# A change to a kernel

A Trainium2 kernel in Tile for eight cores. Each change is traced through the code before it is run; then its result is given, and at the end why.

## The inputs

From the reference program:

~~~python
kernel_name = 'mk_seq_postln_d1_jaxref_r8_c61703'
_drawn_inputs = setup_float32
def setup_float32(seed: int=0):
    np.random.seed(seed)
    _w = jnp.asarray
    def _L0_attn_setup():
        import jax, jax.numpy as jnp
        import numpy as np
        D_MODEL = 256
        N_HEADS = 16
        HEAD_DIM = D_MODEL // N_HEADS
        ROPE_THETA = 10000.0
        BATCH = 2
        SEQ_LEN = 256
        def _apply_rope(x):
            S = x.shape[2]
            inv_freq = 1.0 / ROPE_THETA ** (jnp.arange(0, HEAD_DIM, 2, dtype=jnp.float32) / HEAD_DIM)
            t = jnp.arange(S, dtype=jnp.float32)
            freqs = jnp.outer(t, inv_freq)
            cos = jnp.cos(freqs)
            sin = jnp.sin(freqs)
            x1 = x[..., 0::2]
            x2 = x[..., 1::2]
            rot = jnp.stack([x1 * cos - x2 * sin, x1 * sin + x2 * cos], axis=-1)
            return rot.reshape(x.shape)
        key = jax.random.key(0)
        ks = jax.random.split(key, 5)
        scale = 1.0 / np.sqrt(D_MODEL)
        x = jax.random.normal(ks[0], (BATCH, SEQ_LEN, D_MODEL), dtype=jnp.float32)
        Wq = jax.random.normal(ks[1], (D_MODEL, D_MODEL), dtype=jnp.float32) * scale
        Wk = jax.random.normal(ks[2], (D_MODEL, D_MODEL), dtype=jnp.float32) * scale
        Wv = jax.random.normal(ks[3], (D_MODEL, D_MODEL), dtype=jnp.float32) * scale
        Wo = jax.random.normal(ks[4], (D_MODEL, D_MODEL), dtype=jnp.float32) * scale
        return {'x': x, 'Wq': Wq, 'Wk': Wk, 'Wv': Wv, 'Wo': Wo}
    _L0_attn_in = _L0_attn_setup()
    def _L0_ffn_setup():
        import jax, jax.numpy as jnp
        import numpy as np
        def _sparsify_2to4(h):
            B, S, I = h.shape
            g = h.reshape(B, S, I // 4, 4)
            a = jnp.abs(g)
            _, idx = jax.lax.top_k(a, 2)
            pos = jnp.arange(4)
            mask = (pos == idx[..., 0:1]) | (pos == idx[..., 1:2])
            return (g * mask.astype(g.dtype)).reshape(B, S, I)
        key = jax.random.key(0)
        k1, k2, k3, k4 = jax.random.split(key, 4)
        B, S, H, I = (4, 256, 256, 1024)
        x = jax.random.normal(k1, (B, S, H), dtype=jnp.float32)
        w_gate = jax.random.normal(k2, (H, I), dtype=jnp.float32) / np.sqrt(H)
        w_up = jax.random.normal(k3, (H, I), dtype=jnp.float32) / np.sqrt(H)
        w_down = jax.random.normal(k4, (I, H), dtype=jnp.float32) / np.sqrt(I)
        return {'x': x, 'w_gate': w_gate, 'w_up': w_up, 'w_down': w_down}
    _L0_ffn_in = _L0_ffn_setup()
    _d = {'L0_attn_x': _L0_attn_in['x'], 'L0_attn_Wq': _L0_attn_in['Wq'], 'L0_attn_Wk': _L0_attn_in['Wk'], 'L0_attn_Wv': _L0_attn_in['Wv'], 'L0_attn_Wo': _L0_attn_in['Wo'], 'L0_ffn_w_gate': _L0_ffn_in['w_gate'], 'L0_ffn_w_up': _L0_ffn_in['w_up'], 'L0_ffn_w_down': _L0_ffn_in['w_down']}
    _x0 = _d['L0_attn_x']
    _d['L0_attn_x'] = jax.random.normal(jax.random.fold_in(jax.random.key(0), 1), (8, 512, 256), dtype=_x0.dtype)
    del _x0
    return _d
def setup_float32(seed=0):
    import zlib
    import numpy as np
    out = dict(_drawn_inputs(seed))
    spreads = {}
    factors = {}
    for name, (base, spread) in spreads.items():
        noise = np.random.default_rng([zlib.crc32(name.encode()), seed]).standard_normal(out[name].shape)
        drawn = base * np.exp(spread * noise) if base else spread * noise
        out[name] = jnp.asarray(drawn.astype(out[name].dtype))
    for name, factor in factors.items():
        out[name] = (out[name] * factor).astype(out[name].dtype)
    return out
def setup_inputs():
    return {k: jnp.asarray(v).astype(jnp.bfloat16) for k, v in setup_float32(0).items()}
~~~

## The kernel

This version passes the check below.

~~~python
import contextlib
import re
import ml_dtypes
import numpy as np
import concourse.bass as bass
from concourse import mybir
from concourse.kernels.custom_comms import collective
from concourse.libnrt import CoreAddress, get_dma_mask_from_physical, logical_to_physical_core_id
BF = mybir.dt.bfloat16
F32 = mybir.dt.float32
U16 = mybir.dt.uint16
U32 = mybir.dt.uint32
ALU = mybir.AluOpType
ACT = mybir.ActivationFunctionType
S, D, NH, HD, I = 512, 256, 16, 16, 1024
NB = 4
P = 128
RLO, RHI = 1e-30, 1e20
def input_shard_spec():
    return {"L0_attn_x": (("core_a", "core_b", "hbm"), None, None)}
def _tables():
    inv = 1.0 / 10000.0 ** (np.arange(0, HD, 2, dtype=np.float64) / HD)
    ang = np.arange(S, dtype=np.float64)[None, :] * inv[:, None]
    cos = np.repeat(np.cos(ang), 2, axis=0)
    sin = np.repeat(np.sin(ang), 2, axis=0)
    rope = np.tile(np.concatenate([cos, sin], 0), (4, 1))
    d = np.zeros((32, 32))
    for j in range(8):
        e, o = 2 * j, 2 * j + 1
        for src, v in [(e, 1.0), (16 + o, -1.0)]:
            d[src, e] += v
            d[src, 16 + o] -= v
        for src, v in [(16 + e, 1.0), (o, 1.0)]:
            d[src, o] += v
            d[src, 16 + e] += v
    dd = np.kron(np.eye(4), d)
    return np.concatenate([dd, rope], 1).astype(ml_dtypes.bfloat16)
class Op:
    def __init__(self, name, eng, fn, deps, uses, at):
        self.name, self.eng, self.fn, self.deps, self.uses, self.at = name, eng, fn, deps, uses, at
        self.prio = 0.0
class Plan:
    HOP = 190.0
    SAME = {"PE": 0.0, "ACT": 100.0, "DVE": 60.0, "POOL": 100.0, "IN": 0.0}
    def __init__(self, singles, pairs):
        self.ops, self.by = [], {}
        self.free = {"one": list(singles), "pair": list(pairs)}
        self.jobs = {}
        self.bank = {}
    STAGES = (
        (r"(x\d|id|wk|wq|tab|wv|xr|wo|wg|wu|wd|w.T\d?)$", None, -9.0),
        (r"(tx|xT)(\d)$", 2, -2.0),
        (r"(kp|qp|k2|kx|kd|qx)(\d)$", 2, -1.2),
        (r"(vp|va)(\d)$", 2, -1.1),
        (r"(s|e|m|m0|m1|pv)(\d)_\d_\d$", 2, -0.7),
        (r"(rec|at|ta|aT|z|x1|tb|x1T)(\d)$", 2, -0.5),
        (r"(bs|ba|ve|nb|rs)a(\d)$", 2, -0.5),
        (r"(g|u|th|t1|sg|us|h)(\d)_\d$", 2, 0.3),
        (r"(a|mx|mn|c|wa|wb|dd|e|ka|kb|hk)(\d)[pq]?(_\d)?$", 2, 0.6),
        (r"(za|zd|own)(\d)$", 2, 1.4),
        (r"(bs|ba|ve|nb|rs)f(\d)$", 2, 1.4),
    )
    def level(self, name):
        for pat, grp, lv in self.STAGES:
            m = re.match(pat, name)
            if m:
                return lv + (int(m.group(grp)) if grp else 0)
        return -9.0
    def given(self, name, at):
        self.op(name, {"IN": 0.0}, None, [], at=at)
    def job(self, name, kind="one"):
        self.jobs[name] = kind
    def op(self, name, eng, fn, deps, uses=(), at=0.0):
        o = Op(name, eng, fn, [self.by[d] for d in deps], list(uses), at)
        assert name not in self.by, name
        self.by[name] = o
        self.ops.append(o)
    def solve(self):
        for o in self.ops:
            o.prio = 0.0
        for o in reversed(self.ops):
            o.prio += min(o.eng.values())
            for d in o.deps:
                d.prio = max(d.prio, o.prio + self.HOP)
        for o in self.ops:
            o.prio -= 1e6 * self.level(o.name)
        users = {j: sum(j in o.uses for o in self.ops) for j in self.jobs}
        left = set(self.ops)
        end, on, order = {}, {}, []
        busy = dict.fromkeys(self.SAME, 0.0)
        freed = []
        t = 0.0
        while left:
            for e in [x for x in freed if x[0] <= t]:
                freed.remove(e)
                self.free[self.jobs[e[1]]].append(self.bank[e[1]])
            nxt = []
            started = False
            for o in sorted(left, key=lambda o: -o.prio):
                if any(d in left for d in o.deps):
                    continue
                want = [j for j in o.uses if j not in self.bank]
                best = None
                for e, dur in o.eng.items():
                    if e == "POOL" and re.match("[kq]x|h\\d", o.name):
                        continue
                    r = o.at
                    for d in o.deps:
                        r = max(r, end[d] + (self.SAME[e] if on[d] == e else 0.0 if on[d] == "IN" else self.HOP))
                    s = max(r, busy[e])
                    if best is None or s + dur < best[1]:
                        best = (s, s + dur, e)
                s, f, e = best
                if s > t:
                    nxt.append(s)
                    continue
                if any(len(self.free[self.jobs[j]]) < sum(self.jobs[k] == self.jobs[j] for k in want) for j in want):
                    continue
                for j in want:
                    self.bank[j] = self.free[self.jobs[j]].pop(0)
                left.discard(o)
                end[o], on[o] = t + o.eng[e], e
                if e != "IN":
                    busy[e] = end[o]
                order.append((t, len(order), o, e))
                for j in o.uses:
                    users[j] -= 1
                    if users[j] == 0:
                        freed.append((max(end[q] for q in end if j in q.uses) + self.HOP, j))
                started = True
            if started:
                continue
            nxt += [x[0] for x in freed if x[0] > t]
            nxt = [x for x in nxt if x > t]
            assert nxt, ("stuck", [o.name for o in left])
            t = min(nxt)
        self.order = [(o, e) for _, _, o, e in sorted(order, key=lambda x: (x[0], x[1])) if o.fn and e != "IN"]
        self.span = max(end.values())
def kernel(tc, ins, outs):
    nc = tc.nc
    x, out = ins["L0_attn_x"], outs[0]
    ENG = {"PE": nc.tensor, "ACT": nc.scalar, "DVE": nc.vector, "POOL": nc.gpsimd}
    T = mybir.EngineType
    ALL = {T.PE, T.Activation, T.DVE, T.Pool}
    with contextlib.ExitStack() as st:
        sb = st.enter_context(tc.sbuf_pool(name="sb", bufs=1))
        pm = st.enter_context(tc.psum_pool(name="pm", bufs=1))
        def tile(name, shape, dt=BF):
            return sb.tile([P] + shape, dt, name=name)
        ones = [pm.tile([P, 512], F32, name="one%d" % k) for k in range(4)]
        pairs = [pm.tile([P, 2, 512], F32, name="pair%d" % k) for k in range(2)]
        plan = Plan(ones, pairs)
        tab = nc.inline_tensor(_tables(), name="tabs")
        consts, idt, ngt = tile("consts", [640]), tile("idt", [P]), tile("ngt", [P])
        dmat, rope, ident, neg = consts[:, 0:128], consts[:, 128:640], idt[:], ngt[:]
        xs = tile("xs", [NB, D])
        w = {n: tile("w" + n, [2, D]) for n in "qkvo"}
        wg, wu, wd = tile("wg", [2, I]), tile("wu", [2, I]), tile("wd", [2, 4, D + 2])
        def rows(nm):
            return ins["L0_" + nm][:, :].rearrange("(b p) d -> p b d", p=P)
        warm = tile("warm", [S])
        nc.vector.memset(warm[:].bitcast(U32), 0)
        nc.vector.memset(ident, 1.0)
        nc.vector.memset(neg, 0.0)
        nc.gpsimd.affine_select(out=ident, in_=ident, pattern=[[-1, P]], compare_op=ALU.is_equal, fill=0.0, base=0, channel_multiplier=1)
        nc.gpsimd.affine_select(out=neg, in_=neg, pattern=[[1, P]], compare_op=ALU.is_ge, fill=-1e30, base=0, channel_multiplier=-1)
        nc.sync.dma_start(w["k"][:], rows("attn_Wk"))
        nc.scalar.dma_start(xs[:, 0], x[0, 0:P, :])
        nc.sync.dma_start(w["q"][:], rows("attn_Wq"))
        nc.scalar.dma_start(consts[:], tab[:, :])
        nc.sync.dma_start(w["v"][:], rows("attn_Wv"))
        for b in range(1, NB):
            nc.sync.dma_start(xs[:, b], x[0, b * P : (b + 1) * P, :])
        nc.sync.dma_start(w["o"][:], rows("attn_Wo"))
        for t, nm in ((wg, "gate"), (wu, "up")):
            for b in range(2):
                nc.sync.dma_start(t[:, b], ins["L0_ffn_w_" + nm][b * P : (b + 1) * P, :])
        for a in range(2):
            nc.sync.dma_start(wd[:, a, :, 0:D], ins["L0_ffn_w_down"][a * 4 * P : (a + 1) * 4 * P, :].rearrange("(j r) h -> j r h", r=4))
        for n, at in (("warm", 580), ("x0", 3000), ("id", 1350), ("neg", 1600), ("wk", 2750), ("wq", 3600), ("tab", 4100), ("wv", 4500), ("xr", 5100), ("wo", 5500), ("wg", 7100), ("wu", 8700), ("wd", 10300), ("ncol", 0)):
            plan.given(n, at)
        vaug = [tile("vaug%d" % b, [NH, HD + 1]) for b in range(NB)]
        for b in range(NB):
            nc.vector.memset(vaug[b][:, :, HD : HD + 1], 1.0)
        mhalf = tile("mhalf", [1], F32)
        nc.vector.memset(mhalf[:], -0.5)
        kd = [tile("kd%d" % b, [4, P]) for b in range(NB)]
        qx = [tile("qx%d" % b, [4, P]) for b in range(NB)]
        xT = [tile("xT%d" % b, [2, P]) for b in range(NB)]
        wqT, wkT = ([tile("w%sT%d" % (n, ib), [2 * D]) for ib in range(2)] for n in "qk")
        wvT, woT = tile("wvT", [2, D]), tile("woT", [2, D])
        own = [tile("own%d" % b, [D]) for b in range(NB)]
        gat = tile("gat", [NB, 8, D])
        part = nc.dram_tensor("part", [S, D], BF)
        whole = nc.dram_tensor("whole", [8 * S, D], BF)
        op, B = plan.op, plan.bank
        def copy(eng, o, i):
            (eng.copy if eng is nc.scalar else eng.tensor_copy)(o, i)
        def tr_x(b):
            j = "tx%d" % b
            plan.job(j)
            def pe(_):
                ps = B[j][:].bitcast(BF)
                for ib in range(2):
                    nc.tensor.transpose(ps[:, ib * P : (ib + 1) * P], xs[:, b, ib * P : (ib + 1) * P], ident)
            op(j, {"PE": 150}, pe, ["x0" if b == 0 else "xr", "id"], [j])
            op(
                "xT%d" % b, {"DVE": 200, "ACT": 264},
                lambda e: copy(e, xT[b][:], B[j][:].bitcast(BF)[:, 0 : 2 * P].rearrange("p (i q) -> p i q", i=2)), [j], [j],
            )
        def tr_w(n, dst, dup):
            for ibs in ([(0,), (1,)] if dup else [(0, 1)]):
                nm = "tw%s%d" % (n, ibs[0])
                plan.job(nm)
                def pe(_, ibs=ibs, j=nm):
                    ps = B[j][:].bitcast(BF)[:, 0 : 2 * D].rearrange("p (i q) -> p i q", i=2)
                    for ib in ibs:
                        for b in range(2):
                            nc.tensor.transpose(ps[:, ib, b * P : (b + 1) * P], w[n][:, b, ib * P : (ib + 1) * P], ident)
                op(nm, {"PE": 150 * len(ibs)}, pe, ["w" + n, "id"], [nm])
                def ev(e, ib=ibs[0], j=nm):
                    ps = B[j][:].bitcast(BF)[:, 0 : 2 * D].rearrange("p (i q) -> p i q", i=2)
                    if not dup:
                        copy(e, dst[:], ps)
                    else:
                        o4 = dst[ib][:].rearrange("p (h t r) -> p h t r", t=2, r=HD)
                        copy(e, o4, ps[:, ib].rearrange("p (h r) -> p h r", r=HD).unsqueeze(2).to_broadcast([P, NH, 2, HD]))
                op("w%sT%s" % (n, ibs[0] if dup else ""), {"DVE": 331, "ACT": 478}, ev, [nm], [nm])
        moved = {}
        def first(name, dst, j, scale):
            def f(e):
                e.activation(dst, B[j][:].rearrange("p (g q) -> p g q", g=4), ACT.Copy, scale=scale)
                moved[name] = dst
            op(name, {"IN": 0.0, "ACT": 478}, f, [j], [j])
        def proj(b):
            rp = rope[:, b * P : (b + 1) * P].unsqueeze(1).to_broadcast([P, 4, P])
            kx = tile("kx%d" % b, [4, P])
            jk, jq, j2 = "kp%d" % b, "qp%d" % b, "k2%d" % b
            for j in (jk, jq, j2):
                plan.job(j)
            def pe(j, wT):
                def f(_):
                    ps = B[j][:].rearrange("p (g q) -> p g q", g=4)
                    for g in range(4):
                        for ib in range(2):
                            nc.tensor.matmul(ps[:, g], wT[ib][:, g * P : (g + 1) * P], xT[b][:, ib], start=ib == 0, stop=ib == 1)
                return f
            op(jk, {"PE": 560}, pe(jk, wkT), ["xT%d" % b, "wkT0", "wkT1"], [jk])
            first("ck%d" % b, kd[b][:], jk, 1.0)
            op("kx%d" % b, {"DVE": 602, "POOL": 1105}, lambda e: e.tensor_mul(kx[:], moved.get("ck%d" % b, B[jk][:].rearrange("p (g q) -> p g q", g=4)), rp), [jk, "ck%d" % b, "tab"], [jk])
            op(jq, {"PE": 560}, pe(jq, wqT), ["xT%d" % b, "wqT0", "wqT1"], [jq])
            op(j2, {"PE": 270}, lambda e: e.matmul(B[j2][:], dmat, kx[:].rearrange("p g q -> p (g q)"), start=True, stop=True), ["kx%d" % b, "tab"], [j2])
            op("kd%d" % b, {"ACT": 478, "DVE": 602}, lambda e: copy(e, kd[b][:], B[j2][:].rearrange("p (g q) -> p g q", g=4)), [j2], [j2])
            first("cq%d" % b, qx[b][:], jq, 1.0)
            op("qx%d" % b, {"DVE": 602, "POOL": 1105}, lambda e: e.tensor_mul(qx[b][:], moved.get("cq%d" % b, B[jq][:].rearrange("p (g q) -> p g q", g=4)), rp), [jq, "cq%d" % b, "tab"], [jq])
        def vproj(b):
            j = "vp%d" % b
            plan.job(j)
            def pe(_):
                for ib in range(2):
                    nc.tensor.matmul(B[j][:, 0:D], xT[b][:, ib], wvT[:, ib, :], start=ib == 0, stop=ib == 1)
            op(j, {"PE": 300}, pe, ["xT%d" % b, "wvT"], [j])
            op("va%d" % b, {"ACT": 264, "DVE": 331}, lambda e: copy(e, vaug[b][:, :, 0:HD], B[j][:, 0:D].rearrange("p (h r) -> p h r", h=NH)), [j], [j])
        exps, pts = [], []
        recs = tile("recs", [NB, NH, 1], F32)
        def attention(i):
            kbs = [i] + list(range(i))
            work = [(kb, n) for kb in kbs for n in range(2)]
            jo = "o%d" % i
            plan.job(jo)
            pvs = []
            for kb, n in work:
                nm = "%d_%d_%d" % (i, kb, n)
                js = "s" + nm
                plan.job(js, "pair")
                pt = tile("pt" + nm, [2, 4, P])
                pts.append(pt)
                if kb == i == 0:
                    def mask(_, js=js):
                        for t in range(2):
                            o = B[js][:, t].rearrange("p (g q) -> p g q", g=4)
                            nc.tensor.matmul(o, ident, neg.unsqueeze(1).to_broadcast([P, 4, P]), start=True, stop=False)
                    op("m" + nm, {"PE": 700}, mask, ["neg", "id"], [js])
                def sc(_, kb=kb, n=n, js=js):
                    sp = B[js][:].rearrange("p t (g q) -> p t g q", g=4)
                    for g in range(4):
                        for t in range(2):
                            r = slice(32 * (2 * n + t), 32 * (2 * n + t) + 32)
                            nc.tensor.matmul(sp[:, t, g], kd[kb][r, g], qx[i][r, g], start=i > 0, stop=i > 0 or g == 3, tile_position=(r.start, 0))
                op(js, {"PE": 400}, sc, ["kd%d" % kb, "qx%d" % i] + (["m" + nm] if kb == i == 0 else []), [js])
                op(
                    "e" + nm, {"ACT": 904},
                    lambda e, pt=pt, js=js: e.activation(pt[:], B[js][:].rearrange("p t (g q) -> p t g q", g=4), ACT.Exp, scale=0.25),
                    [js], [js],
                )
                exps.append("e" + nm)
                last = ["e" + nm]
                if kb == i > 0:
                    def causal(e, pt=pt):
                        p = pt[:].rearrange("p t g q -> p (t g) q")
                        e.affine_select(out=p, in_=p, pattern=[[0, 8], [1, P]], compare_op=ALU.is_ge, fill=0.0, base=0, channel_multiplier=-1)
                    op("m" + nm, {"POOL": 1030}, causal, last)
                    last = ["m" + nm]
                pvs.append((kb, n, nm, pt, last))
            prev = []
            for kb, n, nm, pt, last in pvs:
                def pv(_, kb=kb, n=n, pt=pt):
                    o = B[jo][:, 0 : NH * (HD + 1)].rearrange("p (h r) -> p h r", h=NH)
                    for t in range(2):
                        for g in range(4):
                            h = 4 * g + 2 * n + t
                            nc.tensor.matmul(
                                o[:, h], pt[:, t, g], vaug[kb][:, h], start=(kb, n, t, g) == (i, 0, 0, 0), stop=(kb, n, t, g) == (kbs[-1], 1, 1, 3)
                            )
                op("pv" + nm, {"PE": 260}, pv, last + ["va%d" % kb] + prev, [jo])
                prev = ["pv" + nm]
            rec, at = recs[:, i], tile("at%d" % i, [D])
            aT, x1 = tile("aT%d" % i, [2, P]), tile("x1%d" % i, [D])
            jt, jz = "ta%d" % i, "z%d" % i
            plan.job(jt)
            plan.job(jz)
            o = lambda: B[jo][:, 0 : NH * (HD + 1)].rearrange("p (h r) -> p h r", h=NH)
            op("rec%d" % i, {"DVE": 165}, lambda e: e.reciprocal(rec, o()[:, :, HD : HD + 1]), prev, [jo])
            op(
                "at%d" % i, {"DVE": 335},
                lambda e: e.tensor_mul(at[:].rearrange("p (h r) -> p h r", h=NH), o()[:, :, 0:HD], rec.to_broadcast([P, NH, HD])),
                ["rec%d" % i], [jo],
            )
            def tp(_):
                for b in range(2):
                    nc.tensor.transpose(B[jt][:].bitcast(BF)[:, b * P : (b + 1) * P], at[:, b * P : (b + 1) * P], ident)
            op(jt, {"PE": 150}, tp, ["at%d" % i], [jt])
            op("aT%d" % i, {"DVE": 198, "ACT": 264}, lambda e: copy(e, aT[:].rearrange("p i q -> p (i q)"), B[jt][:].bitcast(BF)[:, 0:D]), [jt], [jt])
            def zz(_):
                z = B[jz][:, 0:D]
                for b in range(2):
                    nc.tensor.matmul(z, aT[:, b], woT[:, b], start=b == 0, stop=False)
                for b in range(2):
                    nc.tensor.matmul(z[:, b * P : (b + 1) * P], xT[i][:, b], ident, start=False, stop=b == 1)
            op(jz, {"PE": 560}, zz, ["aT%d" % i, "woT"], [jz])
            layernorm("a%d" % i, jz, x1[:], "x1%d" % i)
            return x1
        def layernorm(tg, jz, dst, name):
            stt, mv, nb, ve, rs = (tile(n + tg, [k], F32) for n, k in (("stt", 6), ("mv", 2), ("nb", 1), ("ve", 1), ("rs", 1)))
            z = lambda: B[jz][:, 0:D]
            pw = lambda e: e.tensor_tensor(rs[:], ve[:], mhalf[:], ALU.pow)
            if tg in ("f0", "f1", "f2"):
                s2, m2 = tile("s2" + tg, [1], F32), tile("m2" + tg, [1], F32)
                jk = tile("jk" + tg, [D])
                nm = lambda: B[jz][:, D : D + 1]
                def bias(e):
                    if e is nc.scalar:
                        e.activation(nb[:], nm(), ACT.Copy, scale=rs[:])
                    else:
                        e.tensor_mul(nb[:], nm(), rs[:])
                op("sb" + tg, {"ACT": 360}, lambda e: e.activation(jk[:], z(), ACT.Square, scale=D**-0.5, accum_out=s2[:]), [jz], [jz])
                op("sd" + tg, {"ACT": 188}, lambda e: e.activation(m2[:], nm(), ACT.Square), [jz], [jz])
                op("ve" + tg, {"DVE": 70}, lambda e: e.scalar_tensor_tensor(ve[:], s2[:], 1e-5, m2[:], ALU.add, ALU.subtract), ["sb" + tg, "sd" + tg])
                op("rs" + tg, {"POOL": 505}, pw, ["ve" + tg])
                op("nb" + tg, {"ACT": 188, "DVE": 130}, bias, ["rs" + tg], [jz])
                op(name, {"ACT": 452, "DVE": 452}, lambda e: e.activation(dst, z(), ACT.Identity, bias=nb[:], scale=rs[:]) if e is nc.scalar else e.tensor_scalar(dst, z(), rs[:], nb[:], ALU.mult, ALU.add), ["nb" + tg], [jz])
                return
            op("bs" + tg, {"DVE": 331}, lambda e: e.bn_stats(stt[:], z()), [jz], [jz])
            op("ba" + tg, {"DVE": 75}, lambda e: e.bn_aggr(mv[:], stt[:]), ["bs" + tg])
            op("ve" + tg, {"DVE": 69}, lambda e: e.tensor_scalar_add(ve[:], mv[:, 1:2], 1e-5), ["ba" + tg])
            op("rs" + tg, {"POOL": 505}, pw, ["ve" + tg])
            if tg[1] == "3":
                xm = tile("xm" + tg, [D], F32)
                op("nb" + tg, {"DVE": 70}, lambda e: e.tensor_single_scalar(nb[:], mv[:, 0:1], -1.0, ALU.mult), ["ba" + tg])
                def centre(e):
                    if e is nc.scalar:
                        e.activation(xm[:], z(), ACT.Identity, bias=nb[:])
                    else:
                        e.tensor_scalar(xm[:], z(), nb[:], None, ALU.add)
                def scale(e):
                    if e is nc.scalar:
                        e.activation(dst, xm[:], ACT.Copy, scale=rs[:])
                    else:
                        e.tensor_scalar(dst, xm[:], rs[:], None, ALU.mult)
                op("xm" + tg, {"DVE": 452, "ACT": 452}, centre, ["nb" + tg], [jz])
                op(name, {"DVE": 260, "ACT": 400}, scale, ["xm" + tg, "rs" + tg])
            else:
                op(name, {"DVE": 452}, lambda e: e.tensor_scalar(dst, z(), mv[:, 0:1], rs[:], ALU.subtract, ALU.mult), ["rs" + tg], [jz])
        def ffn(i, x1):
            jt = "tb%d" % i
            plan.job(jt)
            x1T, h = tile("x1T%d" % i, [2, P]), tile("h%d" % i, [2, 4, P])
            def tp(_):
                for b in range(2):
                    nc.tensor.transpose(B[jt][:].bitcast(BF)[:, b * P : (b + 1) * P], x1[:, b * P : (b + 1) * P], ident)
            op(jt, {"PE": 150}, tp, ["x1%d" % i], [jt])
            op("x1T%d" % i, {"DVE": 198, "ACT": 264}, lambda e: copy(e, x1T[:].rearrange("p i q -> p (i q)"), B[jt][:].bitcast(BF)[:, 0:D]), [jt], [jt])
            for jb in range(2):
                nm = "%d_%d" % (i, jb)
                jg, ju = "g" + nm, "u" + nm
                for j, ww, wn in ((jg, wg, "wg"), (ju, wu, "wu")):
                    plan.job(j)
                    def gu(_, j=j, ww=ww, jb=jb):
                        ps = B[j][:].rearrange("p (r q) -> p r q", r=4)
                        for r in range(4):
                            for b in range(2):
                                nc.tensor.matmul(ps[:, r], ww[:, b, jb * 512 + r : (jb + 1) * 512 : 4], x1T[:, b], start=b == 0, stop=b == 1)
                    op(j, {"PE": 800}, gu, ["x1T%d" % i, wn], [j])
                v = lambda j: B[j][:].rearrange("p (r q) -> p r q", r=4)
                if i >= 2:
                    sg = tile("sg" + nm, [4, P])
                    op("sg" + nm, {"ACT": 478}, lambda e, j=jg, sg=sg: e.activation(sg[:], v(j), ACT.Silu), [jg, "tl"], [jg])
                    first("us" + nm, h[:, jb], ju, 1.0)
                    op(
                        "h" + nm, {"DVE": 602, "POOL": 1105},
                        lambda e, j=ju, jb=jb, sg=sg, nm=nm: e.tensor_mul(h[:, jb], sg[:], moved.get("us" + nm, v(j))),
                        ["sg" + nm, "us" + nm, ju], [ju],
                    )
                else:
                    th, t1 = tile("th" + nm, [4, P]), tile("t1" + nm, [4, P])
                    op("th" + nm, {"ACT": 478}, lambda e, j=jg, th=th: e.activation(th[:], v(j), ACT.Tanh, scale=0.5), [jg], [jg])
                    op("t1" + nm, {"DVE": 602}, lambda e, j=jg, th=th, t1=t1: e.scalar_tensor_tensor(t1[:], th[:], 1.0, v(j), ALU.add, ALU.mult), ["th" + nm], [jg])
                    first("us" + nm, h[:, jb], ju, 0.5)
                    def act_h(e, j=ju, jb=jb, t1=t1, nm=nm):
                        if "us" + nm in moved:
                            e.tensor_mul(h[:, jb], t1[:], moved["us" + nm])
                        else:
                            e.scalar_tensor_tensor(h[:, jb], t1[:], 0.5, v(j), ALU.mult, ALU.mult)
                    op("h" + nm, {"DVE": 602, "POOL": 1105}, act_h, ["t1" + nm, "us" + nm, ju], [ju])
            for k, sl in ((("", slice(0, 2)),) if i < 3 else (("p", slice(0, 1)), ("q", slice(1, 2)))):
                n = sl.stop - sl.start
                q = "%d%s" % (i, k)
                a, mm, wl = (tile(t + q, [n, 4, P]) for t in ("a", "mm", "wl"))
                ke, ko = (tile(t + q, [n, 2, P]) for t in ("ke", "ko"))
                c, e2, dd = tile("c" + q, [n, 2, P]), tile("e" + q, [n, 2, P]), tile("dd" + q, [n, 1, P])
                hh = h[:, sl]
                ev, od = a[:, :, 0::2], a[:, :, 1::2]
                f = lambda cyc: {"DVE": 65 + cyc * n / 2}
                f2 = lambda first: {"DVE": 65 + 135 * n, "POOL": 552 * n}
                fc = lambda cyc: {"DVE": 65 + cyc * n / 2, "POOL": 410 + 1130 * n}
                def inv(e, o, p):
                    if e is nc.scalar:
                        e.activation(o, p, ACT.Copy, scale=-1.0, bias=1.0)
                    else:
                        e.tensor_scalar(o, p, -1.0, 1.0, ALU.mult, ALU.add)
                def ge(e, o, p, q):
                    if e is nc.gpsimd:
                        e.tensor_sub(o, p, q)
                        e.tensor_single_scalar(o, o, 0.0, ALU.is_ge)
                    else:
                        e.tensor_tensor(o, p, q, ALU.is_ge)
                hd = ["h%d_%d" % (i, jb) for jb in range(sl.start, sl.stop)]
                def mag(e, a=a, hh=hh):
                    if e is nc.scalar:
                        e.activation(a[:], hh, ACT.Abs)
                    else:
                        e.tensor_single_scalar(a[:].bitcast(U16), hh.bitcast(U16), 0x7FFF, ALU.bitwise_and)
                op("a" + q, {"DVE": 65 + 135 * n, "ACT": 52 + 430 * n}, mag, hd)
                op("mx" + q, f(270), lambda e, mm=mm, ev=ev, od=od: e.tensor_tensor(mm[:, :, 0::3], ev, od, ALU.max), ["a" + q])
                op("mn" + q, f(270), lambda e, mm=mm, ev=ev, od=od: e.tensor_tensor(mm[:, :, 1:3], ev, od, ALU.min), ["a" + q])
                op("c" + q, fc(270), lambda e, c=c, ev=ev, od=od: ge(e, c[:], ev, od), ["a" + q])
                op("wa" + q, fc(270), lambda e, wl=wl, mm=mm: ge(e, wl[:, :, 0:2], mm[:, :, 0:2], mm[:, :, 2:4]), ["mx" + q, "mn" + q])
                op("wb" + q, {"POOL": 290 * n, "DVE": 65 + 68 * n, "ACT": 85 + 260 * n}, lambda e, wl=wl: inv(e, wl[:, :, 2:4], wl[:, :, 0:2]), ["wa" + q])
                op("dd" + q, f(137), lambda e, wl=wl, dd=dd: e.tensor_sub(dd[:], wl[:, :, 0:1], wl[:, :, 1:2]), ["wa" + q])
                op("e" + q, f2(1), lambda e, c=c, dd=dd, e2=e2, n=n: e.tensor_mul(e2[:], c[:], dd[:].to_broadcast([P, n, 2, P])), ["c" + q, "dd" + q])
                op("ka" + q, f2(1), lambda e, ke=ke, wl=wl, e2=e2: e.tensor_add(ke[:], wl[:, :, 1:3], e2[:]), ["wb" + q, "e" + q])
                op("kb" + q, f2(0), lambda e, ko=ko, wl=wl, e2=e2: e.tensor_sub(ko[:], wl[:, :, 0::3], e2[:]), ["wb" + q, "e" + q])
                for k, (kk, kn) in enumerate(((ke, "ka"), (ko, "kb"))):
                    hk = tile("hk%d%s" % (k, q), [n, 2, P])
                    hkt[q, k] = hk
                    opts = f2(0)
                    op("hk%s_%d" % (q, k), opts, lambda e, k=k, kk=kk, hk=hk, hh=hh: e.tensor_mul(hk[:], kk[:], hh[:, :, k::2]), [kn + q])
                    for m in range(n):
                        for r in range(2):
                            hks[i, sl.start + m, 2 * r + k] = hk[:, m, r]
            return x1T
        hks, hkt = {}, {}
        junk, ones1 = tile("junk", [1], F32), tile("ones1", [1], F32)
        nc.vector.memset(ones1[:], 1.0)
        ncol = tile("ncol", [1])
        nc.vector.memset(ncol[:], -1.0 / D)
        hsum = tile("hsum", [2, 4, P], F32)
        def fold(k):
            src = wd if k == 0 else hsum
            n = D >> (k + 1)
            return lambda e: e.tensor_add(hsum[:, :, :, 0:n], src[:, :, :, 0:n], src[:, :, :, n : 2 * n])
        for k in range(8):
            op("ws%d" % k, {"POOL": 90 + 2.15 * 8 * (D >> (k + 1))}, fold(k), ["wd" if k == 0 else "ws%d" % (k - 1)])
        op("wm_", {"POOL": 300}, lambda e: e.tensor_single_scalar(wd[:, :, :, D : D + 1], hsum[:, :, :, 0:1], -1.0 / D, ALU.mult), ["ws7"])
        def down(i, x1T):
            jz = "zd%d" % i
            plan.job(jz)
            def mm(jb):
                def f(_):
                    c = D + (i < 3)
                    z = B[jz][:, 0:c]
                    if not jb:
                        for b in range(2):
                            nc.tensor.matmul(z[:, b * P : (b + 1) * P], x1T[:, b], ident, start=b == 0, stop=False)
                            if i < 3:
                                nc.tensor.matmul(z[:, D:c], x1T[:, b], ncol[:], start=False, stop=False)
                    for r in range(4):
                        nc.tensor.matmul(z, hks[i, jb, r], wd[:, jb, r, 0:c], start=False, stop=jb + r == 4)
                return f
            if i < 3:
                op("za%d" % i, {"PE": 850}, mm(0), ["hk%d_%d" % (i, k) for k in range(2)] + ["wd", "wm_", "ncol"], [jz])
                op(jz, {"PE": 1060}, mm(1), ["hk%d_%d" % (i, k) for k in range(2)] + ["za%d" % i], [jz])
            else:
                def own_x(_):
                    for b in range(2):
                        nc.tensor.matmul(B[jz][:, b * P : (b + 1) * P], x1T[:, b], ident, start=b == 0, stop=False)
                def part_mm(jb, k):
                    def f(_):
                        for r in (k, k + 2):
                            nc.tensor.matmul(B[jz][:, 0:D], hks[i, jb, r], wd[:, jb, r, 0:D], start=False, stop=(jb, r) == (1, 3))
                    return f
                op("zx3", {"PE": 215}, own_x, ["x1T3"], [jz])
                last = "zx3"
                for jb, k, nm in ((0, 0, "zp3"), (0, 1, "zq3"), (1, 0, "zr3"), (1, 1, jz)):
                    op(nm, {"PE": 427}, part_mm(jb, k), ["hk3%s_%d" % ("pq"[jb], k), "wd", last], [jz])
                    last = nm
            layernorm("f%d" % i, jz, own[i][:], "own%d" % i)
        for k in range(14):
            plan.job("wm%d" % k)
            op("wm%d" % k, {"PE": 427}, lambda e, k=k: e.matmul(B["wm%d" % k][:], warm[:, 0:P], warm[:], start=True, stop=True), ["warm"], ["wm%d" % k])
        tr_x(0)
        tr_w("k", wkT, True)
        tr_w("q", wqT, True)
        tr_w("v", wvT, False)
        for b in range(1, NB):
            tr_x(b)
        tr_w("o", woT, False)
        for b in range(NB):
            proj(b)
            vproj(b)
        x1 = [attention(i) for i in range(NB)]
        x1T = []
        for i in range(NB):
            if i == 2:
                op("tl", {"ACT": 1505}, lambda e: e.activation(junk[:], ones1[:], ACT.Silu), exps + ["th%d_%d" % (q, j) for q in range(2) for j in range(2)])
            x1T.append(ffn(i, x1[i]))
        for i in range(NB):
            down(i, x1T[i])
            op("ship%d" % i, {"POOL": 420}, (lambda i: lambda e: ship(i))(i), ["own%d" % i])
        t1, t2, gd = (tile(n, [NB * NH]) for n in ("glo", "ghi", "gin"))
        onec = tile("onec", [1])
        nc.vector.memset(onec[:], 1.0)
        good = tile("good", [1], mybir.dt.int32)
        rf = recs[:].rearrange("p b h r -> p (b h r)")
        plan.job("gm")
        op("ga", {"POOL": 330, "DVE": 130}, lambda e: e.tensor_single_scalar(t1[:], rf, RLO, ALU.is_ge), ["rec%d" % i for i in range(NB)])
        op("gb", {"POOL": 330, "DVE": 130}, lambda e: e.tensor_single_scalar(t2[:], rf, RHI, ALU.is_le), ["rec%d" % i for i in range(NB)])
        op("gc", {"POOL": 330, "DVE": 130}, lambda e: e.tensor_mul(gd[:], t1[:], t2[:]), ["ga", "gb"])
        op("gm", {"PE": 100}, lambda e: e.matmul(B["gm"][0:1, 0 : NB * NH], onec[:], gd[:], start=True, stop=True), ["gc"], ["gm"])
        def total(e):
            with nc.allow_low_precision(reason="an integer of at most 8192"):
                e.tensor_reduce(good[0:1, :], B["gm"][0:1, 0 : NB * NH], mybir.AxisListType.X, ALU.add)
        op("gr", {"DVE": 130}, total, ["gm"], ["gm"])
        flags, least = (tile(n, [k], mybir.dt.int32) for n, k in (("flags", 8), ("least", 1)))
        op("flag", {"POOL": 150}, lambda e: tell(), ["gr"])
        op("wait", {"IN": 3500.0}, None, ["flag"])
        op("all", {"DVE": 90}, lambda e: heard(e), ["wait", "own3"])
        plan.solve()
        def exact():
            flat = [t[:].rearrange("p t g q -> p (t g q)") for t in pts]
            QX, XT = tile("QX", [4, S]), flat[14].rearrange("p (b i q) -> p b i q", b=NB, i=2)
            VA, OW, mk = tile("VA", [NB, NH * (HD + 1)]), flat[13], flat[16][:, 0 : S + 3 * P]
            v, a = nc.vector, nc.scalar
            b0, b1, b2 = (ones[q] for q in (0, 1, 2))
            for b in range(NB):
                v.tensor_copy(QX[:, :, b * P : (b + 1) * P], qx[b][:])
                v.tensor_copy(XT[:, b], xT[b][:])
                v.tensor_copy(VA[:, b], vaug[b][:].rearrange("p h r -> p (h r)"))
            nc.gpsimd.memset(mk, 0.0)
            nc.gpsimd.affine_select(out=mk, in_=mk, pattern=[[-1, S + 3 * P]], compare_op=ALU.is_ge, fill=-1e30, base=3 * P, channel_multiplier=1)
            QXf = QX[:].rearrange("p g k -> p (g k)")
            qg, kg = tile("xqg", [P]), tile("xkg", [S])
            sc, mx, nm = flat[15].bitcast(F32), tile("xmx", [1], F32), tile("xnm", [1], F32)
            pb, pT, rc = tile("xpb", [S]), tile("xpT", [NB, P]), tile("xrc", [1], F32)
            at, aT, x1, x1b = tile("xat", [D]), tile("xaT", [2, P]), tile("xx1", [D]), tile("xx1T", [2, P])
            sg, us, h, a2, mm, wl = (t[:] for t in pts[:6])
            cc2, e2, *kk = (t[:, :, 0:2] for t in pts[6:10])
            hk = [t[:, :, 0:2] for t in pts[10:12]]
            dd = pts[12][:, :, 0:1]
            stt, mv, ve, rs = (tile("x" + n, [k], F32) for n, k in (("stt", 6), ("mv", 2), ("ve", 1), ("rs", 1)))
            def norm(z, dst):
                v.bn_stats(stt[:], z)
                v.bn_aggr(mv[:], stt[:])
                v.tensor_scalar_add(ve[:], mv[:, 1:2], 1e-5)
                nc.gpsimd.tensor_tensor(rs[:], ve[:], mhalf[:], ALU.pow)
                v.tensor_scalar(dst, z, mv[:, 0:1], rs[:], ALU.subtract, ALU.mult)
            def turn(dst, src, ps):
                for b in range(2):
                    nc.tensor.transpose(ps[:].bitcast(BF)[:, b * P : (b + 1) * P], src[:, b * P : (b + 1) * P], ident)
                v.tensor_copy(dst[:].rearrange("p i q -> p (i q)"), ps[:].bitcast(BF)[:, 0:D])
            with tc.For_i(0, NB, 1) as i:
                with tc.For_i(0, 4, 1) as g:
                    v.tensor_copy(qg[:], QXf[:, bass.ds(g * S + i * P, P)])
                    for b in range(NB):
                        v.tensor_copy(kg[:, b * P : (b + 1) * P], kd[b][:].rearrange("p g k -> p (g k)")[:, bass.ds(g * P, P)])
                    for hl in range(4):
                        r = slice(32 * hl, 32 * hl + 32)
                        nc.tensor.matmul(b0[:], qg[r, :], kg[r, :], start=True, stop=True, tile_position=(32 * hl, 0))
                        v.tensor_add(sc[:], b0[:], mk[:, bass.ds(i * (-P) + 3 * P, S)])
                        v.reduce_max(mx[:], sc[:], mybir.AxisListType.X)
                        v.tensor_scalar_mul(nm[:], mx[:], -0.25)
                        a.activation(pb[:], sc[:], ACT.Exp, bias=nm[:], scale=0.25)
                        for b in range(NB):
                            nc.tensor.transpose(b1[:].bitcast(BF)[:, b * P : (b + 1) * P], pb[:, b * P : (b + 1) * P], ident)
                        v.tensor_copy(pT[:].rearrange("p b q -> p (b q)"), b1[:].bitcast(BF)[:, 0:S])
                        o = b2[:, 0 : HD + 1]
                        for b in range(NB):
                            nc.tensor.matmul(o, pT[:, b], VA[:, b, bass.ds(g * (4 * HD + 4) + hl * (HD + 1), HD + 1)], start=b == 0, stop=b == NB - 1)
                        v.reciprocal(rc[:], o[:, HD : HD + 1])
                        v.tensor_scalar(at[:, bass.ds(g * (4 * HD) + hl * HD, HD)], o[:, 0:HD], rc[:], None, ALU.mult)
                turn(aT, at, b1)
                z = b0[:, 0:D]
                for b in range(2):
                    nc.tensor.matmul(z, aT[:, b], woT[:, b], start=b == 0, stop=False)
                for b in range(2):
                    nc.tensor.matmul(z[:, b * P : (b + 1) * P], XT[:].rearrange("p n i q -> p (n i q)")[:, bass.ds(i * D + b * P, P)], ident, start=False, stop=b == 1)
                norm(z, x1[:])
                turn(x1b, x1, b1)
                for jb in range(2):
                    for t, (ww, dst) in enumerate(((wg, sg), (wu, us))):
                        ps = pairs[jb][:, t].rearrange("p (r q) -> p r q", r=4)
                        for r in range(4):
                            for b in range(2):
                                nc.tensor.matmul(ps[:, r], ww[:, b, jb * 512 + r : (jb + 1) * 512 : 4], x1b[:, b], start=b == 0, stop=b == 1)
                        a.activation(dst[:, jb], ps, ACT.Copy if t else ACT.Silu)
                v.tensor_mul(h[:], sg[:], us[:])
                v.tensor_single_scalar(a2[:].bitcast(U16), h[:].bitcast(U16), 0x7FFF, ALU.bitwise_and)
                ev, od = a2[:, :, 0::2], a2[:, :, 1::2]
                v.tensor_tensor(mm[:, :, 0::3], ev, od, ALU.max)
                v.tensor_tensor(mm[:, :, 1:3], ev, od, ALU.min)
                v.tensor_tensor(cc2[:], ev, od, ALU.is_ge)
                v.tensor_tensor(wl[:, :, 0:2], mm[:, :, 0:2], mm[:, :, 2:4], ALU.is_ge)
                v.tensor_scalar(wl[:, :, 2:4], wl[:, :, 0:2], -1.0, 1.0, ALU.mult, ALU.add)
                v.tensor_sub(dd[:], wl[:, :, 0:1], wl[:, :, 1:2])
                v.tensor_mul(e2[:], cc2[:], dd[:].to_broadcast([P, 2, 2, P]))
                v.tensor_add(kk[0][:], wl[:, :, 1:3], e2[:])
                v.tensor_sub(kk[1][:], wl[:, :, 0::3], e2[:])
                for k in range(2):
                    v.tensor_mul(hk[k][:], kk[k][:], h[:, :, k::2])
                z = b2[:, 0:D]
                for b in range(2):
                    nc.tensor.matmul(z[:, b * P : (b + 1) * P], x1b[:, b], ident, start=b == 0, stop=False)
                for jb in range(2):
                    for r in range(4):
                        nc.tensor.matmul(z, hk[r % 2][:, jb, r // 2], wd[:, jb, r, 0:D], start=False, stop=jb + r == 4)
                norm(z, OW[:, bass.ds(i * D, D)])
            nc.sync.dma_start(part[:, :].rearrange("(b p) d -> p b d", p=P), OW.rearrange("p (b d) -> p b d", b=NB))
            collective(tc, "AllGather", ALU.bypass, [list(range(8))], [part[:, :]], [whole[:, :]])
            nc.sync.dma_start(out[:, :, :].rearrange("r s d -> (r s) d"), whole[:, :])
        def tell():
            cc.remote_dma_broadcast_einops(flags[0:1, :].unsqueeze(2), good[0:1, :], remote_sem=cc.sems[NB], repeat="R p f -> S p R f")
        def heard(e):
            cc.wait_inc(cc.sems[NB], 16, acquire=[flags[0:1, :]])
            e.tensor_reduce(least[0:1, :], flags[0:1, :], mybir.AxisListType.X, ALU.min)
        def ship(b):
            for arm in tc.SwitchCoreId([T.Pool, T.SP], n=128):
                rank = arm.logical % 8
                base = arm.logical - rank
                if rank:
                    peer = logical_to_physical_core_id(base, arm.node_id_4)
                    ca = CoreAddress.from_physical(peer)
                    mask = get_dma_mask_from_physical(arm.pa.phys, peer)
                    cc.remote_dma(gat[:, b, rank], own[b][:], remote_sem=cc.sems[b], pid=ca.pnc, routing_id=ca.rid, dma_engine_mask=mask)
                else:
                    if b == 0:
                        cc.wait_entry_barrier(synchronizes=[gat[:]])
                    nc.sync.dma_start(out[0, b * P : (b + 1) * P, :], own[b][:])
                    inc = 0
                    for r in range(1, 8):
                        m = get_dma_mask_from_physical(logical_to_physical_core_id(base + r, arm.node_id_4), arm.pa.phys)
                        inc += bin(m).count("1")
                    cc.wait_inc(cc.sems[b], inc, acquire=[gat[:, b]])
                    nc.sync.dma_start(out[1:8, b * P : (b + 1) * P, :].rearrange("r p d -> p r d"), gat[:, b, 1:8])
        with tc.collective(replica_groups=[list(range(8))], shared_outs=[gat[:], flags[0:1, :]], sems=NB + 1) as cc:
            with tc.manual_schedule(engines=ALL):
                for o, e in plan.order:
                    o.fn(ENG[e])
        count = nc.values_load(least[0:1, 0:1], min_val=0, max_val=NB * NH * P)
        with tc.If(count < NB * NH * P):
            exact()
~~~

## The check

Each version is built for the chip and then run in the instruction-level simulator with its race detector on. The run must end, and the outputs must be finite and agree with the reference within bounds. A version can fail by a data race, a semaphore race, a deadlock, NaN or inf, wrong values, a read of memory that it has not written, or a refusal by the build. The simulator fills memory that was never written with NaN and refuses most reads of bytes that still belong to an earlier tile. Tile gives a tile its slot at its first write; tiles of one tag take their slots in the order in which the code first writes them, while other ready work may be reordered; a deadlock over slots is found when the kernel is built.

## Change 1, to the kernel above

~~~diff
--- before.py
+++ after.py
@@ -218,14 +218,17 @@
                         for b in range(2):
                             nc.tensor.transpose(ps[:, ib, b * P : (b + 1) * P], w[n][:, b, ib * P : (ib + 1) * P], ident)
                 op(nm, {"PE": 150 * len(ibs)}, pe, ["w" + n, "id"], [nm])
-                def ev(e, ib=ibs[0], j=nm):
-                    ps = B[j][:].bitcast(BF)[:, 0 : 2 * D].rearrange("p (i q) -> p i q", i=2)
-                    if not dup:
-                        copy(e, dst[:], ps)
-                    else:
-                        o4 = dst[ib][:].rearrange("p (h t r) -> p h t r", t=2, r=HD)
-                        copy(e, o4, ps[:, ib].rearrange("p (h r) -> p h r", r=HD).unsqueeze(2).to_broadcast([P, NH, 2, HD]))
-                op("w%sT%s" % (n, ibs[0] if dup else ""), {"DVE": 331, "ACT": 478}, ev, [nm], [nm])
+                def ev(e, j=nm):
+                    copy(e, dst[:], B[j][:].bitcast(BF)[:, 0 : 2 * D].rearrange("p (i q) -> p i q", i=2))
+                if not dup:
+                    op("w%sT" % n, {"DVE": 331, "ACT": 478}, ev, [nm], [nm])
+                    continue
+                for v in range(2):
+                    def half(e, ib=ibs[0], j=nm, v=v):
+                        ps = B[j][:].bitcast(BF)[:, ib * D + v * P : ib * D + (v + 1) * P]
+                        o4 = dst[ib][:, v * D : (v + 1) * D].rearrange("p (h t r) -> p h t r", t=2, r=HD)
+                        copy(e, o4, ps.rearrange("p (h r) -> p h r", r=HD).unsqueeze(2).to_broadcast([P, NH // 2, 2, HD]))
+                    op("w%sT%d%s" % (n, ibs[0], "ab"[v]), {"DVE": 200, "ACT": 264}, half, [nm], [nm])
         moved = {}
         def first(name, dst, j, scale):
             def f(e):
@@ -238,21 +241,32 @@
             jk, jq, j2 = "kp%d" % b, "qp%d" % b, "k2%d" % b
             for j in (jk, jq, j2):
                 plan.job(j)
-            def pe(j, wT):
-                def f(_):
-                    ps = B[j][:].rearrange("p (g q) -> p g q", g=4)
-                    for g in range(4):
-                        for ib in range(2):
-                            nc.tensor.matmul(ps[:, g], wT[ib][:, g * P : (g + 1) * P], xT[b][:, ib], start=ib == 0, stop=ib == 1)
-                return f
-            op(jk, {"PE": 560}, pe(jk, wkT), ["xT%d" % b, "wkT0", "wkT1"], [jk])
-            first("ck%d" % b, kd[b][:], jk, 1.0)
-            op("kx%d" % b, {"DVE": 602, "POOL": 1105}, lambda e: e.tensor_mul(kx[:], moved.get("ck%d" % b, B[jk][:].rearrange("p (g q) -> p g q", g=4)), rp), [jk, "ck%d" % b, "tab"], [jk])
-            op(jq, {"PE": 560}, pe(jq, wqT), ["xT%d" % b, "wqT0", "wqT1"], [jq])
-            op(j2, {"PE": 270}, lambda e: e.matmul(B[j2][:], dmat, kx[:].rearrange("p g q -> p (g q)"), start=True, stop=True), ["kx%d" % b, "tab"], [j2])
-            op("kd%d" % b, {"ACT": 478, "DVE": 602}, lambda e: copy(e, kd[b][:], B[j2][:].rearrange("p (g q) -> p g q", g=4)), [j2], [j2])
-            first("cq%d" % b, qx[b][:], jq, 1.0)
-            op("qx%d" % b, {"DVE": 602, "POOL": 1105}, lambda e: e.tensor_mul(qx[b][:], moved.get("cq%d" % b, B[jq][:].rearrange("p (g q) -> p g q", g=4)), rp), [jq, "cq%d" % b, "tab"], [jq])
+            for v, gs in ((("", slice(0, 4)),) if b else (("a", slice(0, 2)), ("b", slice(2, 4)))):
+                n = gs.stop - gs.start
+                t = "%d%s" % (b, v)
+                wk_, wq_ = (["w%sT%d%s" % (c, ib, x) for ib in range(2) for x in (v or "ab")] for c in "kq")
+                rpn = rp[:, gs]
+                q4 = lambda j, gs=gs: B[j][:].rearrange("p (g q) -> p g q", g=4)[:, gs]
+                def pe(j, wT, gs=gs):
+                    def f(_):
+                        ps = B[j][:].rearrange("p (g q) -> p g q", g=4)
+                        for g in range(gs.start, gs.stop):
+                            for ib in range(2):
+                                nc.tensor.matmul(ps[:, g], wT[ib][:, g * P : (g + 1) * P], xT[b][:, ib], start=ib == 0, stop=ib == 1)
+                    return f
+                def turn_k(e, gs=gs):
+                    k = slice(gs.start * P, gs.stop * P)
+                    e.matmul(B[j2][:, k], dmat, kx[:].rearrange("p g q -> p (g q)")[:, k], start=True, stop=True)
+                mul = {"DVE": 65 + 134 * n, **({"POOL": 1105} if b else {})}
+                op("kp" + t, {"PE": 140 * n}, pe(jk, wkT), ["xT%d" % b] + wk_, [jk])
+                op("qp" + t, {"PE": 140 * n}, pe(jq, wqT), ["xT%d" % b] + wq_, [jq])
+                if b:
+                    first("ck%d" % b, kd[b][:], jk, 1.0)
+                    first("cq%d" % b, qx[b][:], jq, 1.0)
+                op("kx" + t, mul, lambda e, gs=gs, rpn=rpn, q4=q4: e.tensor_mul(kx[:, gs], moved.get("ck%d" % b, q4(jk)), rpn), ["kp" + t, "tab"] + ["ck%d" % b] * (b > 0), [jk])
+                op("k2" + t, {"PE": 68 * n}, turn_k, ["kx" + t, "tab"], [j2])
+                op("kd" + t, {"ACT": 50 + 107 * n, "DVE": 65 + 134 * n}, lambda e, gs=gs, q4=q4: copy(e, kd[b][:, gs], q4(j2)), ["k2" + t], [j2])
+                op("qx" + t, mul, lambda e, gs=gs, rpn=rpn, q4=q4: e.tensor_mul(qx[b][:, gs], moved.get("cq%d" % b, q4(jq)), rpn), ["qp" + t, "tab"] + ["cq%d" % b] * (b > 0), [jq])
         def vproj(b):
             j = "vp%d" % b
             plan.job(j)
@@ -283,11 +297,11 @@
                     op("m" + nm, {"PE": 700}, mask, ["neg", "id"], [js])
                 def sc(_, kb=kb, n=n, js=js):
                     sp = B[js][:].rearrange("p t (g q) -> p t g q", g=4)
-                    for g in range(4):
+                    for u in range(4):
                         for t in range(2):
-                            r = slice(32 * (2 * n + t), 32 * (2 * n + t) + 32)
-                            nc.tensor.matmul(sp[:, t, g], kd[kb][r, g], qx[i][r, g], start=i > 0, stop=i > 0 or g == 3, tile_position=(r.start, 0))
-                op(js, {"PE": 400}, sc, ["kd%d" % kb, "qx%d" % i] + (["m" + nm] if kb == i == 0 else []), [js])
+                            r, g = slice(32 * (2 * (u // 2) + t), 32 * (2 * (u // 2) + t) + 32), 2 * n + u % 2
+                            nc.tensor.matmul(sp[:, t, u], kd[kb][r, g], qx[i][r, g], start=i > 0, stop=i > 0 or u == 3, tile_position=(r.start, 0))
+                op(js, {"PE": 400}, sc, ["kd%d%s" % (kb, "" if kb else "ab"[n]), "qx%d%s" % (i, "" if i else "ab"[n])] + (["m" + nm] if kb == i == 0 else []), [js])
                 op(
                     "e" + nm, {"ACT": 904},
                     lambda e, pt=pt, js=js: e.activation(pt[:], B[js][:].rearrange("p t (g q) -> p t g q", g=4), ACT.Exp, scale=0.25),
@@ -308,7 +322,7 @@
                     o = B[jo][:, 0 : NH * (HD + 1)].rearrange("p (h r) -> p h r", h=NH)
                     for t in range(2):
                         for g in range(4):
-                            h = 4 * g + 2 * n + t
+                            h = 4 * (2 * n + g % 2) + 2 * (g // 2) + t
                             nc.tensor.matmul(
                                 o[:, h], pt[:, t, g], vaug[kb][:, h], start=(kb, n, t, g) == (i, 0, 0, 0), stop=(kb, n, t, g) == (kbs[-1], 1, 1, 3)
                             )
~~~

### Trace

Step 1, the hunks in order.
- `tr_w`: for q and k, one evacuation per `ib` becomes two ops, `w%sT%d%s` with suffix a or b. Each reads half of the transposed bank and writes 256 columns of `wqT`/`wkT`.
- `proj`: block 0 is cut into halves a and b (groups 0-1 and 2-3) over the same banks `kp0`, `qp0`, `k20`. `ck0` and `cq0` are gone, and blocks 1-3 keep one part.
- `sc`: a score job now takes groups 2n and 2n+1 over all four 32-row strips, where it took strips 2n and 2n+1 over all four groups. It writes `sp[:, t, u]` in the two banks of a pair, and its deps carry suffixes for block 0.
- `pv`: a new formula for head `h`.

Step 2, `tr_w` columns. `half` reads `ib * D + v * P` for 128 columns. The transposes wrote `ps[:, ib, b*P:(b+1)*P]` of a [P, 2, 256] view, so v=0 is b=0 and v=1 is b=1. For ib=1, v=1 that is columns 384-511, written by the transpose of ib=1, b=1 in the same job. The destination `v * D : (v + 1) * D` splits as 8 × 2 × 16, and the source as 8 × 16 broadcast over 2. Head 8v+k lands at column 32(8v+k), as one 16-head copy would place it. `ib`, `j` and `v` are bound as defaults. The non-dup branch registers `wvT`/`woT` and continues. Layout is right.

Step 3, names. Do all deps exist when looked up? `wk_` for part a is wkT0a, wkT1a; for blocks 1-3, `x in (v or "ab")` gives all four. `main` calls `tr_w("k")` and `tr_w("q")` before `proj`. Scores ask for kd0a/kd0b, qx0a/qx0b when the block is 0, else kd1 and so on, all registered. `ck0`/`cq0` are asked for only when b > 0. In `STAGES`, `kp0a` and `wkT0a` match nothing and take level -9.0, which changes priority only. Nothing is left unresolved.

Step 4, does half a need anything from half b? Part a multiplies with `wT[ib][:, g*P:(g+1)*P]` for g=0,1, columns 0-255, exactly those written by the a evacuations. Part b uses 256-511. `turn_k` multiplies columns 0-255 or 256-511 of `kx` by `dmat`, and these columns come from `kx0a` or `kx0b`. `rp[:, gs]` is [P, 2, P] beside q4's [P, 2, P]. `mul` for block 0 offers DVE only, so no Pool read of PSUM arises; for other blocks `solve` skips POOL for names beginning kx or qx. Every operand is written before use.

Step 5, written bits in the split banks. `kp0b` begins with `start=ib == 0` at g=2 and clears the bits of the whole bank, including g=0,1. Those groups ended with ib=1 and are never accumulated again, and per the Trainium skill's PSUM page the flag clears bits and not data. So `kx0a` reads sound values even after `kp0b`. The same holds for `k20a`/`k20b`. A DVE read of the bank beside PE writes is a pair of two engines on one PSUM tensor, which Tile serializes by bank. No fault here.

Step 6, could the plan get stuck over banks? `kp0` and `qp0` are held until kx0b and qx0b, which need evacuated weights and `tab` but no further bank. `k20` needs one bank; even with kp1 and qp1 holding the remaining two singles, kx1 and qx1 release them without needing k21. There is no cycle.

Step 7, heads. Job n, slot (t, u): strip 2(u//2)+t, group 2n+u%2, head 4·group+strip. For n=0, t=0, u=2: strip 2, group 0, head 2; `pv` gives 4·(0+0)+2·1+0 = 2. For n=1, t=1, u=3: strip 3, group 3, head 15; `pv` gives 4·3+2+1 = 15. Over n, t, u all sixteen heads appear once. First and last flags in `pv` sit on the same (kb, n, t, g) positions. Values agree if the matmuls execute cleanly.

Step 8, which row tiles write which bank? Before the change, r depended on `2 * n + t`, and the bank is t. Job n=0 wrote bank 0 from strip 0 only and bank 1 from strip 1 only: one row tile per bank. After the change, with t inner:
- u=0: strip 0 → bank 0, strip 1 → bank 1, group 2n.
- u=1: strip 0 → bank 0, strip 1 → bank 1, group 2n+1.
- u=2: strip 2 (rows 64-95) → bank 0, strip 3 (rows 96-127) → bank 1.
- u=3: the same strips as u=2.
So bank 0 receives `tile_position` (0, 0) at u=1, and two instructions later (64, 0) at u=2. Bank 1 gets (32, 0) and then (96, 0).

Step 9, does anything order those two? The output is 128 partitions for each, so all quadrants are shared; the columns differ (u=1: 128-255, u=2: 256-383). Disjoint columns do not help: the collision is by bank × quadrant. The TensorE page says matmuls on different row groups run concurrently, starting about 4 ns apart, and the PSUM page says different row tiles may not access one bank at once and leaves the ordering to software. Completion in program order does not prevent overlap: u1t0 still streams its 128 columns when u2t0 starts in strip 2. Between them stands only u1t1, in strip 1, which blocks neither. `sc` is one PE op with no wait inside, and Tile gives two TensorE instructions queue order only, stated as insufficient across row tiles into one bank. So the pair is open in every score job, for i=0 and for i>0.

Step 10, does another strip user show separation? In `exact`, strips write `b0` in turn, but `v.tensor_add(sc[:], b0[:], ...)` reads b0 between two strips, so a wait falls there. In `sc` no reader stands between u=1 and u=2. For i=0 the `mask` matmuls use all 128 rows and so share every row group with what follows; that orders mask against strips, not strip 0 against strip 2.

Step 11, weighing. Weights, halves, names, written bits, banks and head order all close. The open place is `nc.tensor.matmul(sp[:, t, u], ...)`, where strips t and 2+t now share bank t with no ordering. It is present from the first score job, ahead of any value comparison. The forecast is a PSUM bank conflict reported as a data race; the remaining doubt is whether the detector models row-tile overlap.

Verdict before the run: it fails with a data race (chance of passing: 24 in 100).

### Result

The version failed with a data race.

~~~text
concourse.bass_interp.WorkerRaceCondition: Worker process crashed during simulation: 1 (exit code 1), 2 (exit code 1), 3 (exit code 1), 4 (exit code 1), 5 (exit code 1), 6 (exit code 1), 7 (exit code 1), 8 (exit code 1)
Worker 1 raised bass_rust.PsumBankConflict: PSUM bank conflict (core 0): PE WRITE(pair0_104) and the earlier PE WRITE(pair0_104) both use PSUM bank 4, partitions 0-31, and nothing orders them: the earlier instruction is PE instruction #122 and engine PE is only synchronized with PE instructions through #106. PSUM collision: two Tensor Engine matmuls from different row tiles (stationary operands at SBUF partitions 0 and 64, tiling mode 32x128) write the same PSUM bank quadrant (partitions 0-127 and 0-127) without ordering. The PE array runs different row tiles of one tiling mode concurrently; o [cut]
Prior Instruction I-430 :  PE Matmult out=[dt.float32@pair0_104_set+128:[[1024, 128], [1, 128]]] in=[dt.bfloat16@qx0_154_set+128:[[512, 32], [1, 128]], dt.bfloat16@kd0_150_set+128:[[512, 32], [1, 128]]] start_tensor_calc=False stop_tensor_calc=False tile_size=(32, 128) tile_position=(0, 0) ldweights=False  layer=timed_kernel
Current Instruction I-432 :  PE Matmult out=[dt.float32@pair0_104_set+256:[[1024, 128], [1, 128]]] in=[dt.bfloat16@qx0_154_set+32768:[[512, 32], [1, 128]], dt.bfloat16@kd0_150_set+32768:[[512, 32], [1, 128]]] start_tensor_calc=False stop_tensor_calc=False tile_size=(32, 128) tile_position=(64, 0) ldweights=False  layer=timed_kernel
Prior Instruction Traceback:
File "kernel.py", line 691, in kernel
o.fn(ENG[e])
File "kernel.py", line 303, in sc
nc.tensor.matmul(sp[:, t, u], kd[kb][r, g], qx[i][r, g], start=i > 0, stop=i > 0 or u == 3, tile_position=(r.start, 0))
~~~

## Trying a fix

Step 9 found it: I-430 is u=1 at `tile_position` (0, 0), I-432 is u=2 at (64, 0), both writing bank 4 of `pair0_104`. Each bank needs a single strip again; the half split can move into the order of groups within a job.

~~~diff
--- before.py
+++ after.py
@@ -53,5 +53,5 @@
         (r"(kp|qp|k2|kx|kd|qx)(\d)$", 2, -1.2),
         (r"(vp|va)(\d)$", 2, -1.1),
-        (r"(s|e|m|m0|m1|pv)(\d)_\d_\d$", 2, -0.7),
+        (r"(s|sa|e|m|m0|m1|pv)(\d)_\d_\d$", 2, -0.7),
         (r"(rec|at|ta|aT|z|x1|tb|x1T)(\d)$", 2, -0.5),
         (r"(bs|ba|ve|nb|rs)a(\d)$", 2, -0.5),
@@ -296,11 +296,15 @@
                             nc.tensor.matmul(o, ident, neg.unsqueeze(1).to_broadcast([P, 4, P]), start=True, stop=False)
                     op("m" + nm, {"PE": 700}, mask, ["neg", "id"], [js])
-                def sc(_, kb=kb, n=n, js=js):
+                def sc(_, kb=kb, n=n, js=js, gs=range(0 if i else 2, 4)):
                     sp = B[js][:].rearrange("p t (g q) -> p t g q", g=4)
-                    for u in range(4):
+                    for g in gs:
                         for t in range(2):
-                            r, g = slice(32 * (2 * (u // 2) + t), 32 * (2 * (u // 2) + t) + 32), 2 * n + u % 2
-                            nc.tensor.matmul(sp[:, t, u], kd[kb][r, g], qx[i][r, g], start=i > 0, stop=i > 0 or u == 3, tile_position=(r.start, 0))
-                op(js, {"PE": 400}, sc, ["kd%d%s" % (kb, "" if kb else "ab"[n]), "qx%d%s" % (i, "" if i else "ab"[n])] + (["m" + nm] if kb == i == 0 else []), [js])
+                            r = slice(32 * (2 * n + t), 32 * (2 * n + t) + 32)
+                            nc.tensor.matmul(sp[:, t, g], kd[kb][r, g], qx[i][r, g], start=i > 0, stop=i > 0 or g == 3, tile_position=(r.start, 0))
+                if i == 0:
+                    op("sa" + nm, {"PE": 200}, lambda e, sc=sc: sc(e, gs=range(2)), ["kd0a", "qx0a", "m" + nm], [js])
+                kdeps = ["kd%d" % kb] if kb else ["kd0a", "kd0b"]
+                qdeps = ["qx%d" % i] if i else ["qx0b", "sa" + nm]
+                op(js, {"PE": 400 if i else 200}, sc, kdeps + qdeps, [js])
                 op(
                     "e" + nm, {"ACT": 904},
@@ -323,5 +327,5 @@
                     for t in range(2):
                         for g in range(4):
-                            h = 4 * (2 * n + g % 2) + 2 * (g // 2) + t
+                            h = 4 * g + 2 * n + t
                             nc.tensor.matmul(
                                 o[:, h], pt[:, t, g], vaug[kb][:, h], start=(kb, n, t, g) == (i, 0, 0, 0), stop=(kb, n, t, g) == (kbs[-1], 1, 1, 3)
~~~

Bank t of a job now hears only strip 2n+t. For i=0, `sa` writes groups 0-1 after half a, and the job's second op writes groups 2-3 after half b, onto the bits the mask set. `pv` takes heads 4g+2n+t to match. New risks are the interleaving of other PE work between the two ops, a shifted plan, and a fault in the split projections that the first stop hid. Both jobs hold a pair each, and two exist, so a pass is likely. Chance of passing: 85 in 100.

The patched version passed the check.

The run confirms that the patch cures the fault; it was not run on a chip. Each bank has one strip per job again, and no wait was added. The patch gives up the change's regrouping: for i=0, `e0_0_0` and its `pv` now wait for half b, where job n=0 needed only half a. Of the attention ops for i=0, only the score matmuls of groups 0-1 keep the early start; the exp could be split by groups as well. No run tested the new `STAGES` entry alone.

## Why change 1 failed

Two TensorE writes from different row tiles of one tiling mode may not share a PSUM bank quadrant without an ordering from software, even at disjoint columns. The rule is on the Trainium skill's PSUM page, and queue order does not supply that ordering.

Before the change, `r` followed `2 * n + t` and the bank followed `t`, so each bank had one strip per job, and the exp read it before the next job could reuse it. A run on the chip would be expected to go wrong too: the PSUM page measured error 1004 at four or more fp32 columns per matmul, and these write 128.

The trace in hindsight. The forecast was right. Steps 8 and 9 decided it, and both hold. The doubt left in step 11, "whether the detector models row-tile overlap", is settled: it does.

Step 3 holds where it says "`kp0a` and `wkT0a` match nothing and take level -9.0". The same is true of `kx0a`, `qx0b`, `kd0a` and `k20a`, whose unsplit names had level -1.2. For `wkT0a` the priority level does not change, since the unsplit `wkT0` already had level -9.0. Step 3 slips in naming a `main`, which the code does not have: the calls stand in `kernel`, in the order that the step states.

Step 7's head formula went with the regrouping: the patched version puts back `h = 4 * g + 2 * n + t`, and its pass shows that scores and heads agree in that version. Step 10's wait in `exact`, from `v.tensor_add(sc[:], b0[:], ...)`, holds by the printed lines; the message does not test it.

To carry over. When a change regroups row-tiled matmuls, list for each PSUM bank the row tiles whose matmuls write it; more than one row tile of one tiling mode in the same bank quadrant needs an ordering that queue order does not give, even at disjoint columns. The `mask` matmuls over all 128 rows are not such a pair with the strips: the patched version keeps both in one bank.
